# A change to a kernel

A Trainium2 kernel in raw Bass. Each change is traced through the code before it is run; then its result is given, and at the end why.

## The inputs

The reference program's inputs, by name, type and shape:

~~~text
x: float32 [2, 256, 256]
ctx_2048: float32 [2, 512, 256]
L0_attn_W_q: float32 [256, 256]
L0_attn_W_kv: float32 [256, 256]
L0_attn_W_o: float32 [256, 256]
L0_xattn_wq: float32 [256, 2048]
L0_xattn_wk: float32 [256, 512]
L0_xattn_wv: float32 [256, 512]
L0_xattn_wo: float32 [2048, 256]
L0_xattn_wk_ctx: float32 [256, 512]
L0_xattn_wv_ctx: float32 [256, 512]
L0_xattn_q_norm_w: float32 [128]
L0_xattn_k_norm_w: float32 [128]
L0_ffn_w_gate: float32 [1024, 256]
L0_ffn_w_up: float32 [1024, 256]
L0_ffn_w_down: float32 [256, 1024]
~~~

## The kernel

This version passes the check below. Parts that the changes do not touch are left out, as marked.

~~~python
from contextlib import ExitStack
import concourse.bass as bass
from concourse import mybir
F32 = mybir.dt.float32
F32R = mybir.dt.float32r
F16 = mybir.dt.float16
BF16 = mybir.dt.bfloat16
F8 = mybir.dt.float8e4
U32 = mybir.dt.uint32
I32 = mybir.dt.int32
ALU = mybir.AluOpType
ACT = mybir.ActivationFunctionType
AX = mybir.AxisListType
P = 128
B, L, D, T = 2, 256, 256, 512
SH, SD = 16, 16
NH, NKV, HD = 16, 4, 128
REP = NH // NKV
F = 1024
MXB = 32
TT = B * L // P
KD = D // P
CT = T // P
KT = CT + L // P
NG = B * NKV
W = 512
UNITS = [(kt, qb) for kt in range(KT) for qb in range(2) if kt < KT - 1 or qb == 1]
NU = len(UNITS)
PBUF, SBANKS, LAG = 4, 3, 2
VW = HD + 1
WSCALE = 256.0
RMS_EPS, LN_EPS = 1e-6, 1e-5
EXPONENT = 0x7F800000
LIMIT = 60.0
CTX0, WKC, WVC, CTX1, WK, WV, WQ, WO, FFN = 0, 1, 2, 3, 4, 5, 6, 10, 14
CHUNKS = 20
RING = 3
ACT_SPLITS = WQ + 2
ITEMS = B * CT + TT
# ... lines 40 to 59 left out
            order.append(("split", c))
    return order + [("q_turn", 0), ("q_turn", 1)]
SPLIT_AT = dict(zip((0, 2, 5, 6, 8, 10), range(ACT_SPLITS, FFN)))
QUANTISE_AT = {(1 + k // 6, (0, 4, 5, 7, 8, 10)[k % 6]): divmod(k, 4) for k in range(24)}
FFN_TURN_AT = {(1, 10): 0, (2, 10): 1, (3, 0): 2, (3, 10): 3, (4, 10): 4, (5, 0): 5}
FFN_AT = {
    (4, 9): [("norm", 0, 0, 0)], (4, 10): [("quantise_x", 0, 0, 0)],
    (5, 0): [("norm", 1, 0, 0)], (5, 1): [("quantise_x", 1, 0, 0)],
    (5, 3): [("turn_x", 0, 0, 6)], (5, 4): [("gate_up", 0, 0, 7)], (5, 10): [("gate_up", 0, 1, 7)],
    (6, 0): [("gate_up", 0, 2, 6)], (6, 3): [("gate_up", 0, 3, 6)], (6, 4): [("turn_x", 1, 0, 7)],
    (6, 5): [("silu", 0, 0, 0)], (6, 7): [("quantise_i", 0, 0, 0)], (6, 10): [("turn_i", 0, 0, 7)],
    (7, 0): [("down", 0, 0, 6)], (7, 1): [("gate_up", 1, 0, 7), ("finish", 0, 0, 6)], (7, 2): [("gate_up", 1, 1, 6)],
    (7, 3): [("gate_up", 1, 2, 7)], (7, 4): [("gate_up", 1, 3, 6)],
    (7, 5): [("silu", 1, 0, 0)], (7, 7): [("quantise_i", 1, 0, 0)], (7, 9): [("turn_i", 1, 0, 6)], (7, 10): [("down", 1, 0, 6), ("finish", 1, 0, 6)],
}
FFN_LAST = [("norm", 2, 0, 0), ("norm", 3, 0, 0), ("quantise_x", 2, 0, 0), ("turn_x", 2, 0, 4), ("quantise_x", 3, 0, 0)]
FFN_LAST += [("gate_up", 2, c, c) for c in range(4)]
FFN_LAST += [("silu", 2, 0, 0), ("turn_x", 3, 0, 3)]
FFN_LAST += [("gate_up", 3, c, 4 + c) for c in range(4)]
FFN_LAST += [("silu", 3, 0, 4), ("quantise_i", 2, 0, 0), ("turn_i", 2, 0, 0), ("down", 2, 0, 1), ("quantise_i", 3, 0, 4),
             ("finish", 2, 0, 1), ("turn_i", 3, 0, 2), ("down", 3, 0, 3), ("finish", 3, 0, 3)]
def decoder_layer(nc, a, out):
    with ExitStack() as ctx:
        def sb(name, shape, dt):
            return ctx.enter_context(nc.sbuf_tensor(name, shape, dt))
        def sem(name):
            return ctx.enter_context(nc.semaphore(name))
        table = sb("table", [P, 3 * P], F32)
        ident, wqn, wkn = (table[:, m * P:(m + 1) * P] for m in range(3))
        ones = sb("ones", [P, P], F32)
        ident_b = sb("ident_b", [P, P], BF16)
        causal_b = sb("causal_b", [P, P], BF16)
        rope = sb("rope", [P, 4, 256], F32)
        small = sb("small", [P, 448], F32)
        shift = small[:, 0:1]
        bound = small[:, 1:4]
        minus_half = small[:, 4:8]
# ... lines 97 to 99 left out
        mean_var = small[:, 208:212].rearrange("p (i c) -> p i c", i=2)
        rowsum = small[:, 212:220]
        block_w = [small[:, o:o + 32] for o in (228, 260, 292)]
        block_a = [small[:, o:o + 32] for o in (352, 384, 416)]
        rms_in = small[:, 324:340].rearrange("p (i c) -> p i c", i=4)
        ring = sb("ring", [P, RING, 1024], F32)
        pair = sb("pair", [P, FFN, 2, 1024], F16)
        x_tok = sb("x_tok", [P, TT, D], F32)
        x1 = sb("x1", [P, TT, D], F32)
# ... lines 109 to 118 left out
        o_pair = sb("o_pair", [P, 2, 1024], F16)
        scratch = sb("scratch", [P, 11008], F32)
        tail = scratch[:, 5120:11008]
        p_f = scratch[:, 0:PBUF * W].rearrange("p (i n) -> p i n", i=PBUF)
        o_tok = scratch[:, 2048:3072].rearrange("p (q h d) -> p q h d", q=2, h=REP)
# ... lines 124 to 140 left out
        silu = (tail[:, 0:1024], ring[:, 0])
        up = tail[:, 1024:2048]
        y8 = tail[:, 2048:2304].bitcast(F8)
        clipped = tail[:, 2304:2816].bitcast(BF16)
        iq = tail[:, 2816:3840].bitcast(BF16).rearrange("p (i n) -> p i n", i=2)
        iq_t = tail[:, 3840:4864].bitcast(BF16).rearrange("p (i k n) -> p i k n", i=2, k=F // P)
        xq = tail[:, 4864:5120].bitcast(BF16).rearrange("p (i n) -> p i n", i=2)
# ... lines 148 to 151 left out
        ps = ctx.enter_context(nc.psum_tensor("ps", [P, 8, W], F32))
        def scores_bank(u):
            return ps[:, u % SBANKS]
        def o_place(qb, h):
            return (3 + qb, h) if h < 3 else (5, qb)
        def o_slots(bank):
            slots = 3 if bank < 5 else 2
            return ps[:, bank, 0:slots * VW].rearrange("p (c e) -> p c e", c=slots)
        def half16(bank):
            return bank.bitcast(BF16)
        S = {n: sem(n) for n in (
# ... lines 163 to 174 left out
        block = ctx.enter_context(nc.Block())
        def ring_arrived(eng, c):
            eng.wait_ge(ring_in[c % RING], 16 * (c // RING + 1))
# ... lines 178 to 194 left out
        def _(sp):
            sp.dma_start(w_in[:, 0], a["w_q"].rearrange("(t p) i -> p t i", p=P)).then_inc(S["d_w_in"], 16)
            sp.dma_start(w_in[:, 1], a["w_kv"].rearrange("(t p) i -> p t i", p=P)).then_inc(S["d_w_in"], 16)
            for c in range(CHUNKS):
                if c >= RING:
                    prev = c - RING
                    if prev < FFN:
                        sp.wait_ge(S["split_low"], prev + 1)
                    else:
                        sp.wait_ge(S["w_quantised"], prev - FFN + 1)
                src = chunk_source(c)
                sp.dma_start(ring[:, c % RING].rearrange("p (k n) -> p k n", k=src.shape[1]), src)\
                    .then_inc(ring_in[c % RING], 16)
            for tt in range(TT):
                sp.wait_ge(S["y_done"], tt + 1)
                sp.dma_start(out.rearrange("(t p) n -> p t n", p=P)[:, tt, :], x1[:, tt, :]).then_inc(S["d_out"], 16)
            sp.wait_ge(S["d_out"], 16 * TT)
        @block.gpsimd
        def _(pool):
            pool.memset(ones[:], 1.0).then_inc(S["pool_consts"], 1)
            pool.memset(minus_half, -0.5).then_inc(S["pool_consts"], 1)
            pool.memset(values_in[:, :, :, HD:VW], 1.0).then_inc(S["pool_consts"], 1)
            pool.wait_ge(S["pool_consts"], 2)
            ln = [0]
            def ln_inverse():
                i = ln[0]
                ln[0] += 1
                var = mean_var[:, i % 2, 1:2]
                pool.wait_ge(S["ln_stats"], i + 1)
                pool.tensor_scalar(var, var, LN_EPS, None, ALU.add).then_inc(S["ln_var"], 1)
                pool.wait_ge(S["ln_var"], i + 1)
                pool.tensor_tensor(var, var, minus_half[:, 0:1], ALU.pow).then_inc(S["ln_inv"], 1)
            def rms_inverse(i, slot, k):
                pool.wait_ge(S[k + "_sum"], i + 1)
                pool.tensor_scalar(rms[:, slot, 0:4], rms_in[:, slot, :], 1.0 / HD, RMS_EPS * WSCALE ** 2,
                                   ALU.mult, ALU.add).then_inc(S[k + "_var"], 1)
                pool.wait_ge(S[k + "_var"], i + 1)
                pool.tensor_tensor(rms[:, slot, 0:4], rms[:, slot, 0:4], minus_half, ALU.pow)\
                    .then_inc(S[k + "_inv"], 1)
            def q_half(j):
                scale_heads(j, 2 + j % 2, "q", j % 2, j + 1)
            def scale_heads(i, slot, k, buf, roped):
                rms_inverse(i, slot, k)
                pool.wait_ge(S[k + "_roped"], i + 1)
                if roped:
                    pool.tensor_tensor(rot_a[:, buf], rot_a[:, buf], rot_b[:, buf], ALU.add).then_inc(S[k + "_added"], 1)
                    pool.wait_ge(S[k + "_added"], roped)
                pool.wait_ge(S[k + "_inv"], i + 1)
                u = rot_a[:, buf].rearrange("p (h d) -> p h d", h=REP)
                pool.tensor_tensor(u, u, rms[:, slot, 0:4].unsqueeze(2).broadcast_to([P, 4, HD]), ALU.mult)\
                    .then_inc(S[k + "_scaled"], 1)
            for what, i in order:
                if what == "norm":
                    ln_inverse()
                elif what == "kv_scale":
                    _, _, seq, _ = item_place(i)
                    scale_heads(i, i % 2, "k", i % 2, i - B * CT + 1 if seq else 0)
                elif what == "q_scale":
                    q_half(i)
            def split_high(c):
                ring_arrived(pool, c)
                pool.tensor_scalar(pair[:, c, 0], ring[:, c % RING], WSCALE, 0.0, ALU.mult, ALU.add)\
                    .then_inc(S["split_high_p"], 1)
            def ffn(what, tt, c, bank):
                if what in ("norm", "finish"):
                    ln_inverse()
            for n in range(NG):
                for t in range(NU):
                    if n + 1 < NG and t in (3, 4):
                        q_half(2 * (n + 1) + t - 3)
                    if n == 0 and t in SPLIT_AT:
                        split_high(SPLIT_AT[t])
                    for step in FFN_AT.get((n, t), ()):
                        ffn(*step)
            for step in FFN_LAST:
                ffn(*step)
        @block.scalar
        def _(act):
            act.dma_start(dft, a["dft"]).then_inc(S["d_dft"], 16)
# ... lines 274 to 278 left out
            act.dma_start(rope_in, a["rope"]).then_inc(S["d_table"], 16)
            act.dma_start(x_tok[:], a["x"].rearrange("(t p) n -> p t n", p=P)).then_inc(S["d_x"], 16)
            def take_projection(i, k, bank, buf):
                act.wait_ge(S[k + "_projected"], i + 1)
                act.copy(rot_in[:, buf], bank)
                act.activation(squares[:, buf], bank, ACT.Square).then_inc(S[k + "_out"], 1)
            def q_take(j):
                if j >= 2:
                    act.wait_ge(S["q_roped"], j - 1)
                else:
                    act.wait_ge(S["k_roped"], ITEMS + j - 1)
                take_projection(j, "q", ps[:, 6 + j % 2], j % 2)
            def q_high(j):
                n, half = j // 2, j % 2
                act.wait_ge(S["q_turned"], j + 1)
                if n >= 2:
                    act.wait_ge(S["scored"], (n - 1) * NU)
                act.copy(qt[:, n % 2, 0, half * W:(half + 1) * W], ps[:, 6]).then_inc(S["q_high"], 1)
# ... lines 297 to 344 left out
            def probs(u):
                act.wait_ge(S["scored"], u + 1)
                if u >= PBUF:
                    act.wait_ge(S["pv_done"], u - PBUF + 1)
                act.activation(p_f[:, u % PBUF], scores_bank(u), ACT.Exp, bias=shift, scale=HD ** -0.5)\
                    .then_inc(S["exp_done"], 1)
            def o_high(n):
                act.wait_ge(S["o_turned"], n + 1)
                if n >= 1:
                    act.wait_ge(S["wo_done"], n)
                act.copy(o_pair[:, 0], ps[:, 6:8].rearrange("p c n -> p (c n)")).then_inc(S["o_high"], 1)
            def ffn_take(f):
                act.wait_ge(S["ffn_turned"], f + 1)
                src = half16(ps[:, 7])
                if f < 4:
                    act.copy(w_gate_up_t[:, :, f * W:(f + 1) * W], src.rearrange("p (k n) -> p k n", k=KD))\
                        .then_inc(S["ffn_turn_out"], 1)
                else:
                    act.copy(w_down_t[:, :, (f - 4) * P:(f - 3) * P], src.rearrange("p (k n) -> p k n", k=F // P))\
                        .then_inc(S["ffn_turn_out"], 1)
            def ffn(what, tt, c, bank):
                if what == "turn_x":
                    act.wait_ge(S["xq_turned"], tt + 1)
                    if tt >= 2:
                        act.wait_ge(S["gate_up_done"], 4 * (tt - 1))
                    act.copy(xq_t[:, tt % 2].rearrange("p k n -> p (k n)"), half16(ps[:, bank])[:, 0:256])\
                        .then_inc(S["xq_out"], 1)
                elif what == "silu":
                    gate = silu[tt % 2]
                    if tt < 2:
                        act.wait_ge(S["gate_up_copied"], 4 * (tt + 1))
                        act.activation(gate, gate, ACT.Silu).then_inc(S["silu_done"], 1)
                    else:
                        act.wait_ge(S["gate_up_done"], 4 * (tt + 1))
                        act.wait_ge(S["i_quantised"], tt - 1)
                        act.activation(gate.rearrange("p (c n) -> p c n", c=4), ps[:, bank:bank + 4, 0:256], ACT.Silu)\
                            .then_inc(S["silu_done"], 1)
                elif what == "turn_i":
                    act.wait_ge(S["iq_turned"], tt + 1)
                    if tt >= 2:
                        act.wait_ge(S["down_done"], tt - 1)
                    act.copy(iq_t[:, tt % 2].rearrange("p k n -> p (k n)"), half16(ps[:, bank])).then_inc(S["iq_out"], 1)
            act.wait_ge(S["consts"], 1)
            for n in range(NG):
                for t in range(NU):
                    probs(n * NU + t)
                    if n + 1 < NG and t in (2, 3):
                        q_take(2 * (n + 1) + t - 2)
                    if n >= 1 and t == 6:
                        o_high(n - 1)
                    if n + 1 < NG and t in (7, 9):
                        q_high(2 * (n + 1) + (t - 7) // 2)
                    if (n, t) in FFN_TURN_AT:
                        ffn_take(FFN_TURN_AT[n, t])
                    for step in FFN_AT.get((n, t), ()):
                        ffn(*step)
            o_high(NG - 1)
            for step in FFN_LAST:
                ffn(*step)
        @block.vector
        def _(dve):
            count = {}
            def step(ins, name):
                count[name] = count.get(name, 0) + 1
                ins.then_inc(S[name], 1)
                dve.wait_ge(S[name], count[name])
# ... lines 411 to 424 left out
            def split_low(c, high, scale):
                dst, h = pair[:, c, 1], pair[:, c, 0]
                ring_arrived(dve, c)
                if c < ACT_SPLITS:
                    dve.wait_ge(S["split_high"], high)
                else:
                    dve.wait_ge(S["split_high_p"], high)
                dve.scalar_tensor_tensor(out=dst, in0=ring[:, c % RING], scalar=scale, in1=h,
                                         op0=ALU.mult, op1=ALU.subtract).then_inc(S["split_low"], 1)
# ... lines 434 to 447 left out
            def layer_norm(src, bank, dst, y, done):
                norm_stats(src, bank, y)
                norm_scale(ln[0] - 1, src if bank is None else y, dst, done)
            def heads(v):
                return v.rearrange("p (h c d) -> p h c d", h=4, c=2)
# ... lines 453 to 476 left out
            def q_rotate(j):
                if j >= 2:
                    dve.wait_ge(S["q_turned"], j - 1)
                else:
                    dve.wait_ge(S["k_turned"], ITEMS + j - 1)
                rotate(j, "q", 2 + j % 2, j % 2, 0, j % 2)
            def q_low(j):
                n, half = j // 2, j % 2
                dve.wait_ge(S["q_high"], j + 1)
                cols = slice(half * W, (half + 1) * W)
                dve.tensor_tensor(qt[:, n % 2, 1, cols], ps[:, 6], qt[:, n % 2, 0, cols], ALU.subtract)\
                    .then_inc(S["q_low"], 1)
            for what, i in order:
# ... lines 490 to 512 left out
                        def re_im(v, part):
                            return v.rearrange("p (t a n) -> p t a n", t=2, a=2)[:, :, part]
# ... lines 515 to 542 left out
                elif what == "kv_turn":
                    b, kt, _, _ = item_place(i)
                    dve.wait_ge(S["k_high"], i + 1)
                    dve.tensor_tensor(kt_l[:, b, :, kt * P:(kt + 1) * P], ps[:, 4 + i % 2].rearrange("p (g n) -> p g n", g=NKV),
                                      kt_h[:, b, :, kt * P:(kt + 1) * P], ALU.subtract).then_inc(S["k_low"], 1)
                elif what == "q_scale":
                    q_rotate(i)
                elif what == "q_turn":
                    q_low(i)
            def drain(n):
                dve.wait_ge(S["pv_done"], (n + 1) * NU)
                if n >= 1:
                    dve.wait_ge(S["o_turned"], n)
                for bank in (3, 4, 5):
                    o = o_slots(bank)
                    slots = o.shape[1]
                    inverse = rowsum[:, (bank - 3) * 3:(bank - 3) * 3 + slots]
                    dst = o_tok[:, bank - 3, 0:3] if bank < 5 else o_tok[:, :, 3]
                    step(dve.reciprocal(inverse, o[:, :, HD]), "recip")
                    dve.tensor_tensor(dst, o[:, :, 0:HD], inverse.unsqueeze(2).broadcast_to([P, slots, HD]), ALU.mult)\
                        .then_inc(S["drained"], 1)
            def o_low(n):
                dve.wait_ge(S["o_high"], n + 1)
                dve.tensor_tensor(o_pair[:, 1], ps[:, 6:8].rearrange("p c n -> p (c n)"), o_pair[:, 0], ALU.subtract)\
                    .then_inc(S["o_low"], 1)
            def add_heads(n):
                b = n // NKV
                dve.wait_ge(S["wo_done"], n + 1)
                if n % NKV:
                    dve.wait_ge(S["attn_added"], n)
                res = x1[:, 2 * b:2 * b + 2].rearrange("p t n -> p (t n)")
                dve.scalar_tensor_tensor(out=res, in0=ps[:, 7], scalar=WSCALE ** -2, in1=res, op0=ALU.mult, op1=ALU.add)\
                    .then_inc(S["attn_added"], 1)
            def blocks(v):
                return v.rearrange("p (n e) -> p n e", e=MXB)
            def block_exponents(block, src, nb, name, inv_exp, scale):
                top, inv, sc = (v[:, 0:nb] for v in block)
                step(dve.tensor_reduce(top, blocks(src), AX.X, ALU.max, apply_absolute_value=True), name)
                step(dve.tensor_scalar(top, top, 2.0 ** -100, None, ALU.max), name)
                step(dve.tensor_scalar(top.bitcast(U32), top.bitcast(U32), EXPONENT, None, ALU.bitwise_and), name)
                dve.tensor_scalar(inv.bitcast(I32), top.bitcast(I32), -1.0, float((254 + inv_exp) << 23), ALU.mult, ALU.add)
                step(dve.tensor_scalar(sc, top, scale, None, ALU.mult), name)
            def per_block(v, nb):
                return v[:, 0:nb].unsqueeze(2).broadcast_to([P, nb, MXB])
# ... lines 587 to 603 left out
                    step(dve.tensor_scalar(y, y, 6.0, -6.0, ALU.min, ALU.max), name)
                    dve.tensor_tensor(blocks(w_quant), blocks(y), per_block(block_w[2], 32), ALU.mult)\
                        .then_inc(S["w_quantised"], 1)
            def quantise_activation(src, n, dst, done):
                nb, name = n // MXB, "x_quant_step"
                block_exponents(block_a, src, nb, name, -4, 16.0)
                step(dve.tensor_tensor(blocks(y8[:, 0:n]), blocks(src), per_block(block_a[1], nb), ALU.mult, saturate=False), name)
                step(dve.tensor_scalar(clipped[:, 0:n], y8[:, 0:n], 7.5 / 64, -7.5 / 64, ALU.min, ALU.max), name)
                dve.tensor_tensor(blocks(dst), blocks(clipped[:, 0:n]), per_block(block_a[2], nb), ALU.mult)\
                    .then_inc(S[done], 1)
            def ffn(what, tt, c, bank):
                if what == "norm":
                    dve.wait_ge(S["attn_added"], (tt // 2 + 1) * NKV)
                    layer_norm(x1[:, tt], None, x_tok[:, tt], None, "normed")
                elif what == "quantise_x":
                    dve.wait_ge(S["normed"], TT + tt + 1)
                    if tt >= 2:
                        dve.wait_ge(S["xq_turned"], tt - 1)
                    quantise_activation(x_tok[:, tt], D, xq[:, tt % 2], "x_quantised")
                elif what == "gate_up" and tt < 2:
                    dve.wait_ge(S["gate_up_done"], 4 * tt + c + 1)
                    for dst, part in ((silu[tt % 2], 0), (up, 1)):
                        last = dve.tensor_copy(dst[:, c * 256:(c + 1) * 256], ps[:, bank, part * 256:(part + 1) * 256])
                    last.then_inc(S["gate_up_copied"], 1)
                elif what == "quantise_i":
                    dve.wait_ge(S["silu_done"], tt + 1)
                    gate = silu[tt % 2]
                    if tt < 2:
                        dve.wait_ge(S["gate_up_copied"], 4 * (tt + 1))
                        step(dve.tensor_tensor(gate, gate, up, ALU.mult), "gated")
                    else:
                        dve.wait_ge(S["iq_turned"], tt - 1)
                        inter = gate.rearrange("p (c n) -> p c n", c=4)
                        step(dve.tensor_tensor(inter, inter, ps[:, bank:bank + 4, 256:512], ALU.mult), "gated")
                    quantise_activation(gate, F, iq[:, tt % 2], "i_quantised")
                elif what == "finish":
                    dve.wait_ge(S["down_done"], tt + 1)
                    layer_norm(x_tok[:, tt], ps[:, bank, 0:256], x1[:, tt], y_tail[:, tt % 2], "y_done")
            for n in range(NG):
                for t in range(NU):
                    if n >= 1 and t == 2:
                        drain(n - 1)
                    if n + 1 < NG and t in (3, 4):
                        q_rotate(2 * (n + 1) + t - 3)
                    if n >= 1 and t == 6:
                        o_low(n - 1)
                    if (n, t) in QUANTISE_AT:
                        quantise_weight(*QUANTISE_AT[n, t])
                    if n == 0 and t in SPLIT_AT:
                        split_low(SPLIT_AT[t], SPLIT_AT[t] - ACT_SPLITS + 1, WSCALE)
                    if n >= 1 and t == 9:
                        add_heads(n - 1)
                    if n + 1 < NG and t in (7, 9):
                        q_low(2 * (n + 1) + (t - 7) // 2)
                    for job in FFN_AT.get((n, t), ()):
                        ffn(*job)
            n = NG - 1
            drain(n)
            o_low(n)
            add_heads(n)
            for job in FFN_LAST:
                ffn(*job)
        @block.tensor
        def _(pe):
            free = {bank: None for bank in range(8)}
            def take(bank):
                if free[bank] is not None:
                    pe.wait_ge(S[free[bank][0]], free[bank][1])
            def three(dst, lhs, rhs, start, stop):
                pe.matmul(dst, lhs[0], rhs[0], start=start, stop=False)
                pe.matmul(dst, lhs[0], rhs[1], start=False, stop=False)
                return pe.matmul(dst, lhs[1], rhs[0], start=False, stop=stop)
            def chunk(slot, k):
                return [pair[:, slot, s, k * W:(k + 1) * W] for s in (0, 1)]
            def q_project(j):
                n, half = j // 2, j % 2
                b, g = divmod(n, NKV)
                take(6 + j % 2)
                pe.wait_ge(S["split_low"], WQ + g + 1)
                t0 = (2 * b + half) * P
                for k in range(KD):
                    last = three(ps[:, 6 + j % 2], [x1_pair[:, s, k, t0:t0 + P] for s in (0, 1)], chunk(WQ + g, k), k == 0, k == KD - 1)
                last.then_inc(S["q_projected"], 1)
                free[6 + j % 2] = ("q_out", j + 1)
            def q_turn(j):
                take(6)
                pe.wait_ge(S["q_scaled"], j + 1)
                for h in range(REP):
                    last = pe.transpose(ps[:, 6, h * P:(h + 1) * P], rot_a[:, j % 2, h * P:(h + 1) * P], ident)
                last.then_inc(S["q_turned"], 1)
                free[6] = ("q_low", j + 1)
# ... lines 695 to 788 left out
            def scores(u):
# ... lines 790 to 793 left out
                elif u == 0:
                    pe.wait_ge(S["k_out"], ITEMS)
                    pe.wait_ge(S["v_out"], ITEMS)
                if u % NU == 0:
                    pe.wait_ge(S["q_low"], 2 * n + 2)
                    pe.wait_ge(S["k_low"], ITEMS)
                keys = [k[:, b, g, kt * P:(kt + 1) * P] for k in (kt_h, kt_l)]
                masked = kt - CT == qb
# ... lines 802 to 806 left out
            def values(u):
                n, (kt, qb) = u // NU, UNITS[u % NU]
                b, g = divmod(n, NKV)
                pe.wait_ge(S["exp_done"], u + 1)
                if u == 0:
                    pe.wait_ge(S["pool_consts"], 3)
                if n >= 1 and kt == 0:
                    pe.wait_ge(S["drained"], 3 * n)
                for h in range(REP):
                    bank, slot = o_place(qb, h)
                    last = pe.matmul(ps[:, bank, slot * VW:(slot + 1) * VW], p_f[:, u % PBUF, h * P:(h + 1) * P],
                                     values_in[:, b * KT + kt, g, :], start=(kt == 0 and slot == 0),
                                     stop=((bank, kt, slot) in ((3, KT - 2, 2), (4, KT - 1, 2), (5, KT - 1, 1))))
                last.then_inc(S["pv_done"], 1)
            def o_turn(n):
                take(6)
                take(7)
                pe.wait_ge(S["drained"], 3 * (n + 1))
                for qb in range(2):
                    for h in range(REP):
                        last = pe.transpose(ps[:, 6 + qb, h * P:(h + 1) * P], o_tok[:, qb, h, :], ident)
                last.then_inc(S["o_turned"], 1)
                free[6] = free[7] = ("o_low", n + 1)
            def project_heads(n):
                g = n % NKV
                take(7)
                pe.wait_ge(S["o_low"], n + 1)
                pe.wait_ge(S["split_low"], WO + g + 1)
                for qb in range(2):
                    for h in range(REP):
                        cols = slice(qb * W + h * P, qb * W + (h + 1) * P)
                        last = three(ps[:, 7, qb * 256:(qb + 1) * 256], [o_pair[:, s, cols] for s in (0, 1)],
                                     [pair[:, WO + g, s, h * 256:(h + 1) * 256] for s in (0, 1)], h == 0, h == REP - 1)
                last.then_inc(S["wo_done"], 1)
                free[7] = ("attn_added", n + 1)
            def ffn_turn(f):
                take(7)
                pe.wait_ge(S["w_quantised"], f + 1)
                bank = half16(ps[:, 7])
                for t in range(8):
                    src = ((t % 4) * 256 + (t // 4) * P) if f < 4 else t * P
                    last = pe.transpose(bank[:, t * P:(t + 1) * P], w_quant[:, src:src + P], ident_b[:])
                last.then_inc(S["ffn_turned"], 1)
                free[7] = ("ffn_turn_out", f + 1)
            def ffn(what, tt, c, bank):
                if what == "turn_x":
                    take(bank)
                    pe.wait_ge(S["x_quantised"], tt + 1)
                    for k in range(KD):
                        last = pe.transpose(half16(ps[:, bank])[:, k * P:(k + 1) * P], xq[:, tt % 2, k * P:(k + 1) * P], ident_b[:])
                    last.then_inc(S["xq_turned"], 1)
                    free[bank] = ("xq_out", tt + 1)
                elif what == "gate_up":
                    take(bank)
                    pe.wait_ge(S["xq_out"], tt + 1)
                    pe.wait_ge(S["ffn_turn_out"], 4)
                    for k in range(KD):
                        columns = w_gate_up_t[:, k].rearrange("p (m n) -> p m n", m=2)[:, :, c * 256:(c + 1) * 256]
                        last = pe.matmul(ps[:, bank].rearrange("p (m n) -> p m n", m=2), xq_t[:, tt % 2, k], columns,
                                         start=(k == 0), stop=(k == KD - 1))
                    last.then_inc(S["gate_up_done"], 1)
                    free[bank] = ("gate_up_copied", 4 * tt + c + 1) if tt < 2 else ("gated", tt + 1)
                elif what == "turn_i":
                    take(bank)
                    pe.wait_ge(S["i_quantised"], tt + 1)
                    for k in range(F // P):
                        last = pe.transpose(half16(ps[:, bank])[:, k * P:(k + 1) * P], iq[:, tt % 2, k * P:(k + 1) * P], ident_b[:])
                    last.then_inc(S["iq_turned"], 1)
                    free[bank] = ("iq_out", tt + 1)
                elif what == "down":
                    take(bank)
                    pe.wait_ge(S["iq_out"], tt + 1)
                    pe.wait_ge(S["ffn_turn_out"], 6)
                    for k in range(F // P):
                        last = pe.matmul(ps[:, bank, 0:256], iq_t[:, tt % 2, k], w_down_t[:, k], start=(k == 0), stop=(k == F // P - 1))
                    last.then_inc(S["down_done"], 1)
                    free[bank] = ("residual", TT + tt + 1)
            for n in range(NG):
                for t in range(NU):
# ... lines 886 to 890 left out
                        values(u - LAG)
                    if n + 1 < NG and t == 1:
                        q_project(2 * (n + 1))
                    if n >= 1 and t == 5:
                        o_turn(n - 1)
                    if n >= 1 and t == 7:
                        project_heads(n - 1)
                    if n + 1 < NG and t in (6, 8):
                        q_turn(2 * (n + 1) + (t - 6) // 2)
                    if (n, t) in FFN_TURN_AT:
                        ffn_turn(FFN_TURN_AT[n, t])
                    for step in FFN_AT.get((n, t), ()):
                        ffn(*step)
            for u in range(NG * NU - LAG, NG * NU):
                values(u)
            o_turn(NG - 1)
            project_heads(NG - 1)
            for bank in range(6):
                free[bank] = ("exp_done", NG * NU) if bank < SBANKS else ("drained", 3 * NG)
            for step in FFN_LAST:
                ffn(*step)
def _tables(np):
    i = np.arange(P)
    ident = np.eye(P, dtype=np.float32)
# ... lines 915 to 934 left out
def kernel(**inputs):
# ... lines 936 to 939 left out
    ident, rope, dft, idft, tri = _tables(np)
    norm = [np.broadcast_to(g[f"L0_xattn_{n}_norm_w"], (P, HD)) for n in "qk"]
# ... lines 942 to 951 left out
    aps = {k[3:]: nc.dram_tensor(k, v.shape, mybir.dt.from_np(v.dtype), kind="ExternalInput").ap() for k, v in arrays.items()}
    out = nc.dram_tensor("out_dram", (B * L, D), F32, kind="ExternalOutput").ap()
# ... lines 954 to 957 left out
~~~

## The check

Each version is built for the chip and then run in the instruction-level simulator with its race detector on. The run must end, and the outputs must be finite and agree with the reference within bounds. A version can fail by a data race, a semaphore race, a deadlock, NaN or inf, wrong values, a read of memory that it has not written, or a refusal by the build. The simulator fills memory that was never written with NaN and refuses most reads of bytes that still belong to an earlier tile.

## Change 1, to the kernel above

~~~diff
--- before.py
+++ after.py
@@ -60,24 +60,30 @@
             order.append(("split", c))
     return order + [("q_turn", 0), ("q_turn", 1)]
 SPLIT_AT = dict(zip((0, 2, 5, 6, 8, 10), range(ACT_SPLITS, FFN)))
-QUANTISE_AT = {(1 + k // 6, (0, 4, 5, 7, 8, 10)[k % 6]): divmod(k, 4) for k in range(24)}
-FFN_TURN_AT = {(1, 10): 0, (2, 10): 1, (3, 0): 2, (3, 10): 3, (4, 10): 4, (5, 0): 5}
+QUANTISE_AT = dict(zip(
+    [(1, t) for t in (0, 4, 5, 7, 8, 10)] + [(2, t) for t in (0, 4, 5, 7, 8)] + [(3, t) for t in (0, 4, 5, 7, 8, 10)]
+    + [(4, t) for t in (0, 4, 5, 7, 8, 9)] + [(5, 1)], (divmod(k, 4) for k in range(24))))
+FFN_TURN_AT = {(2, 0): 0, (3, 0): 1, (3, 3): 2, (4, 0): 3, (5, 0): 4, (5, 3): 5}
 FFN_AT = {
-    (4, 9): [("norm", 0, 0, 0)], (4, 10): [("quantise_x", 0, 0, 0)],
-    (5, 0): [("norm", 1, 0, 0)], (5, 1): [("quantise_x", 1, 0, 0)],
-    (5, 3): [("turn_x", 0, 0, 6)], (5, 4): [("gate_up", 0, 0, 7)], (5, 10): [("gate_up", 0, 1, 7)],
-    (6, 0): [("gate_up", 0, 2, 6)], (6, 3): [("gate_up", 0, 3, 6)], (6, 4): [("turn_x", 1, 0, 7)],
-    (6, 5): [("silu", 0, 0, 0)], (6, 7): [("quantise_i", 0, 0, 0)], (6, 10): [("turn_i", 0, 0, 7)],
-    (7, 0): [("down", 0, 0, 6)], (7, 1): [("gate_up", 1, 0, 7), ("finish", 0, 0, 6)], (7, 2): [("gate_up", 1, 1, 6)],
-    (7, 3): [("gate_up", 1, 2, 7)], (7, 4): [("gate_up", 1, 3, 6)],
-    (7, 5): [("silu", 1, 0, 0)], (7, 7): [("quantise_i", 1, 0, 0)], (7, 9): [("turn_i", 1, 0, 6)], (7, 10): [("down", 1, 0, 6), ("finish", 1, 0, 6)],
+    (4, 10): [("norm", 0, 0, 0)], (5, 0): [("quantise_x", 0, 0, 0)], (5, 4): [("turn_x", 0, 0, 7)],
+    (5, 5): [("norm", 1, 0, 0)], (5, 8): [("quantise_x", 1, 0, 0)],
+    (6, 0): [("gate_up", 0, 0, 6)], (6, 3): [("gate_up", 0, 1, 6)], (6, 4): [("gate_up", 0, 2, 7)],
+    (7, 0): [("gate_up", 0, 3, 6)], (7, 1): [("turn_x", 1, 0, 7), ("silu", 0, 0, 0)], (7, 2): [("gate", 0, 0, 0), ("gate_up", 1, 0, 6)],
+    (7, 3): [("gate_up", 1, 1, 7)], (7, 4): [("gate_up", 1, 2, 6), ("quantise_i", 0, 0, 0)],
+    (7, 7): [("turn_i", 0, 0, 6)], (7, 8): [("gate_up", 1, 3, 6)], (7, 9): [("silu", 1, 0, 0), ("down", 0, 0, 6)],
+    (7, 10): [("finish", 0, 0, 6)],
 }
-FFN_LAST = [("norm", 2, 0, 0), ("norm", 3, 0, 0), ("quantise_x", 2, 0, 0), ("turn_x", 2, 0, 4), ("quantise_x", 3, 0, 0)]
-FFN_LAST += [("gate_up", 2, c, c) for c in range(4)]
-FFN_LAST += [("silu", 2, 0, 0), ("turn_x", 3, 0, 3)]
-FFN_LAST += [("gate_up", 3, c, 4 + c) for c in range(4)]
-FFN_LAST += [("silu", 3, 0, 4), ("quantise_i", 2, 0, 0), ("turn_i", 2, 0, 0), ("down", 2, 0, 1), ("quantise_i", 3, 0, 4),
-             ("finish", 2, 0, 1), ("turn_i", 3, 0, 2), ("down", 3, 0, 3), ("finish", 3, 0, 3)]
+FFN_LAST = [
+    [("gate", 1, 0, 0)],
+    [("quantise_i", 1, 0, 0)],
+    [("norm", 2, 0, 0)],
+    [("norm", 3, 0, 0), ("quantise_x", 2, 0, 0), ("turn_x", 2, 0, 0), ("turn_i", 1, 0, 4), ("quantise_x", 3, 0, 0)]
+    + [("gate_up", 2, c, c) for c in range(4)]
+    + [("turn_x", 3, 0, 6), ("down", 1, 0, 5), ("silu", 2, 0, 0), ("finish", 1, 0, 5), ("gate", 2, 0, 0)]
+    + [("gate_up", 3, c, 4 + c) for c in range(4)]
+    + [("silu", 3, 0, 4), ("quantise_i", 2, 0, 0), ("gate", 3, 0, 4), ("turn_i", 2, 0, 0), ("quantise_i", 3, 0, 4),
+       ("down", 2, 0, 1), ("finish", 2, 0, 1), ("turn_i", 3, 0, 2), ("down", 3, 0, 3), ("finish", 3, 0, 3)],
+]
 def decoder_layer(nc, a, out):
     with ExitStack() as ctx:
         def sb(name, shape, dt):
@@ -90,7 +96,7 @@
         ident_b = sb("ident_b", [P, P], BF16)
         causal_b = sb("causal_b", [P, P], BF16)
         rope = sb("rope", [P, 4, 256], F32)
-        small = sb("small", [P, 448], F32)
+        small = sb("small", [P, 480], F32)
         shift = small[:, 0:1]
         bound = small[:, 1:4]
         minus_half = small[:, 4:8]
@@ -100,7 +106,8 @@
         mean_var = small[:, 208:212].rearrange("p (i c) -> p i c", i=2)
         rowsum = small[:, 212:220]
         block_w = [small[:, o:o + 32] for o in (228, 260, 292)]
-        block_a = [small[:, o:o + 32] for o in (352, 384, 416)]
+        block_i = [small[:, o:o + 32] for o in (352, 384, 416)]
+        block_x = [small[:, o:o + 8] for o in (448, 456, 464)]
         rms_in = small[:, 324:340].rearrange("p (i c) -> p i c", i=4)
         ring = sb("ring", [P, RING, 1024], F32)
         pair = sb("pair", [P, FFN, 2, 1024], F16)
@@ -266,8 +273,9 @@
                         split_high(SPLIT_AT[t])
                     for step in FFN_AT.get((n, t), ()):
                         ffn(*step)
-            for step in FFN_LAST:
-                ffn(*step)
+            for steps in FFN_LAST:
+                for step in steps:
+                    ffn(*step)
         @block.scalar
         def _(act):
             act.dma_start(dft, a["dft"]).then_inc(S["d_dft"], 16)
@@ -348,14 +356,15 @@
                     act.wait_ge(S["pv_done"], u - PBUF + 1)
                 act.activation(p_f[:, u % PBUF], scores_bank(u), ACT.Exp, bias=shift, scale=HD ** -0.5)\
                     .then_inc(S["exp_done"], 1)
-            def o_high(n):
-                act.wait_ge(S["o_turned"], n + 1)
-                if n >= 1:
-                    act.wait_ge(S["wo_done"], n)
-                act.copy(o_pair[:, 0], ps[:, 6:8].rearrange("p c n -> p (c n)")).then_inc(S["o_high"], 1)
+            def o_high(n, qb):
+                i = 2 * n + qb
+                act.wait_ge(S["o_turned"], i + 1)
+                if i >= 2:
+                    act.wait_ge(S["wo_done"], i - 1)
+                act.copy(o_pair[:, 0, qb * W:(qb + 1) * W], ps[:, 6 + qb]).then_inc(S["o_high"], 1)
             def ffn_take(f):
                 act.wait_ge(S["ffn_turned"], f + 1)
-                src = half16(ps[:, 7])
+                src = half16(ps[:, 6])
                 if f < 4:
                     act.copy(w_gate_up_t[:, :, f * W:(f + 1) * W], src.rearrange("p (k n) -> p k n", k=KD))\
                         .then_inc(S["ffn_turn_out"], 1)
@@ -387,20 +396,24 @@
             act.wait_ge(S["consts"], 1)
             for n in range(NG):
                 for t in range(NU):
+                    if n + 1 < NG and t == 10:
+                        q_high(2 * (n + 1) + 1)
                     probs(n * NU + t)
                     if n + 1 < NG and t in (2, 3):
                         q_take(2 * (n + 1) + t - 2)
-                    if n >= 1 and t == 6:
-                        o_high(n - 1)
-                    if n + 1 < NG and t in (7, 9):
-                        q_high(2 * (n + 1) + (t - 7) // 2)
+                    if n >= 1 and t in (6, 7):
+                        o_high(n - 1, t - 6)
+                    if n + 1 < NG and t == 8:
+                        q_high(2 * (n + 1))
                     if (n, t) in FFN_TURN_AT:
                         ffn_take(FFN_TURN_AT[n, t])
                     for step in FFN_AT.get((n, t), ()):
                         ffn(*step)
-            o_high(NG - 1)
-            for step in FFN_LAST:
-                ffn(*step)
+            for qb in range(2):
+                o_high(NG - 1, qb)
+            for steps in FFN_LAST:
+                for step in steps:
+                    ffn(*step)
         @block.vector
         def _(dve):
             count = {}
@@ -549,29 +562,29 @@
                     q_rotate(i)
                 elif what == "q_turn":
                     q_low(i)
-            def drain(n):
-                dve.wait_ge(S["pv_done"], (n + 1) * NU)
+            def drain(n, bank):
+                k = (3, 5, 4).index(bank)
+                dve.wait_ge(S["pv_done"], n * NU + (NU - 2 if bank == 3 else NU))
                 if n >= 1:
-                    dve.wait_ge(S["o_turned"], n)
-                for bank in (3, 4, 5):
-                    o = o_slots(bank)
-                    slots = o.shape[1]
-                    inverse = rowsum[:, (bank - 3) * 3:(bank - 3) * 3 + slots]
-                    dst = o_tok[:, bank - 3, 0:3] if bank < 5 else o_tok[:, :, 3]
-                    step(dve.reciprocal(inverse, o[:, :, HD]), "recip")
-                    dve.tensor_tensor(dst, o[:, :, 0:HD], inverse.unsqueeze(2).broadcast_to([P, slots, HD]), ALU.mult)\
-                        .then_inc(S["drained"], 1)
-            def o_low(n):
-                dve.wait_ge(S["o_high"], n + 1)
-                dve.tensor_tensor(o_pair[:, 1], ps[:, 6:8].rearrange("p c n -> p (c n)"), o_pair[:, 0], ALU.subtract)\
-                    .then_inc(S["o_low"], 1)
-            def add_heads(n):
-                b = n // NKV
-                dve.wait_ge(S["wo_done"], n + 1)
+                    dve.wait_ge(S["o_turned"], 2 * n)
+                o = o_slots(bank)
+                slots = o.shape[1]
+                inverse = rowsum[:, k * 3:k * 3 + slots] if k < 2 else rowsum[:, 5:8]
+                dst = o_tok[:, bank - 3, 0:3] if bank < 5 else o_tok[:, :, 3]
+                step(dve.reciprocal(inverse, o[:, :, HD]), "recip")
+                dve.tensor_tensor(dst, o[:, :, 0:HD], inverse.unsqueeze(2).broadcast_to([P, slots, HD]), ALU.mult)\
+                    .then_inc(S["drained"], 1)
+            def o_low(n, qb):
+                dve.wait_ge(S["o_high"], 2 * n + qb + 1)
+                cols = slice(qb * W, (qb + 1) * W)
+                dve.tensor_tensor(o_pair[:, 1, cols], ps[:, 6 + qb], o_pair[:, 0, cols], ALU.subtract).then_inc(S["o_low"], 1)
+            def add_heads(n, qb, bank):
+                i, b = 2 * n + qb, n // NKV
+                dve.wait_ge(S["wo_done"], i + 1)
                 if n % NKV:
-                    dve.wait_ge(S["attn_added"], n)
-                res = x1[:, 2 * b:2 * b + 2].rearrange("p t n -> p (t n)")
-                dve.scalar_tensor_tensor(out=res, in0=ps[:, 7], scalar=WSCALE ** -2, in1=res, op0=ALU.mult, op1=ALU.add)\
+                    dve.wait_ge(S["attn_added"], i - 1)
+                res = x1[:, 2 * b + qb]
+                dve.scalar_tensor_tensor(out=res, in0=ps[:, bank, 0:256], scalar=WSCALE ** -2, in1=res, op0=ALU.mult, op1=ALU.add)\
                     .then_inc(S["attn_added"], 1)
             def blocks(v):
                 return v.rearrange("p (n e) -> p n e", e=MXB)
@@ -604,65 +617,84 @@
                     step(dve.tensor_scalar(y, y, 6.0, -6.0, ALU.min, ALU.max), name)
                     dve.tensor_tensor(blocks(w_quant), blocks(y), per_block(block_w[2], 32), ALU.mult)\
                         .then_inc(S["w_quantised"], 1)
-            def quantise_activation(src, n, dst, done):
+            def activation_exponents(block, src, n):
+                block_exponents(block, src, n // MXB, "x_quant_step", -4, 16.0)
+            def round_activation(block, src, n, dst, done):
                 nb, name = n // MXB, "x_quant_step"
-                block_exponents(block_a, src, nb, name, -4, 16.0)
-                step(dve.tensor_tensor(blocks(y8[:, 0:n]), blocks(src), per_block(block_a[1], nb), ALU.mult, saturate=False), name)
+                step(dve.tensor_tensor(blocks(y8[:, 0:n]), blocks(src), per_block(block[1], nb), ALU.mult, saturate=False), name)
                 step(dve.tensor_scalar(clipped[:, 0:n], y8[:, 0:n], 7.5 / 64, -7.5 / 64, ALU.min, ALU.max), name)
-                dve.tensor_tensor(blocks(dst), blocks(clipped[:, 0:n]), per_block(block_a[2], nb), ALU.mult)\
+                dve.tensor_tensor(blocks(dst), blocks(clipped[:, 0:n]), per_block(block[2], nb), ALU.mult)\
                     .then_inc(S[done], 1)
             def ffn(what, tt, c, bank):
                 if what == "norm":
-                    dve.wait_ge(S["attn_added"], (tt // 2 + 1) * NKV)
+                    dve.wait_ge(S["attn_added"], 2 * NKV * (tt // 2 + 1) - 1 + tt % 2)
                     layer_norm(x1[:, tt], None, x_tok[:, tt], None, "normed")
                 elif what == "quantise_x":
                     dve.wait_ge(S["normed"], TT + tt + 1)
                     if tt >= 2:
                         dve.wait_ge(S["xq_turned"], tt - 1)
-                    quantise_activation(x_tok[:, tt], D, xq[:, tt % 2], "x_quantised")
+                    activation_exponents(block_x, x_tok[:, tt], D)
+                    round_activation(block_x, x_tok[:, tt], D, xq[:, tt % 2], "x_quantised")
                 elif what == "gate_up" and tt < 2:
                     dve.wait_ge(S["gate_up_done"], 4 * tt + c + 1)
                     for dst, part in ((silu[tt % 2], 0), (up, 1)):
                         last = dve.tensor_copy(dst[:, c * 256:(c + 1) * 256], ps[:, bank, part * 256:(part + 1) * 256])
                     last.then_inc(S["gate_up_copied"], 1)
-                elif what == "quantise_i":
+                elif what == "gate":
                     dve.wait_ge(S["silu_done"], tt + 1)
                     gate = silu[tt % 2]
                     if tt < 2:
                         dve.wait_ge(S["gate_up_copied"], 4 * (tt + 1))
                         step(dve.tensor_tensor(gate, gate, up, ALU.mult), "gated")
                     else:
-                        dve.wait_ge(S["iq_turned"], tt - 1)
                         inter = gate.rearrange("p (c n) -> p c n", c=4)
                         step(dve.tensor_tensor(inter, inter, ps[:, bank:bank + 4, 256:512], ALU.mult), "gated")
-                    quantise_activation(gate, F, iq[:, tt % 2], "i_quantised")
+                    activation_exponents(block_i, gate, F)
+                elif what == "quantise_i":
+                    if tt >= 2:
+                        dve.wait_ge(S["iq_turned"], tt - 1)
+                    round_activation(block_i, silu[tt % 2], F, iq[:, tt % 2], "i_quantised")
                 elif what == "finish":
                     dve.wait_ge(S["down_done"], tt + 1)
                     layer_norm(x_tok[:, tt], ps[:, bank, 0:256], x1[:, tt], y_tail[:, tt % 2], "y_done")
             for n in range(NG):
                 for t in range(NU):
+                    if n >= 1 and t == 0:
+                        drain(n - 1, 3)
+                    if n >= 2 and t == 0:
+                        add_heads(n - 2, 1, 7)
                     if n >= 1 and t == 2:
-                        drain(n - 1)
+                        drain(n - 1, 5)
+                        drain(n - 1, 4)
                     if n + 1 < NG and t in (3, 4):
                         q_rotate(2 * (n + 1) + t - 3)
-                    if n >= 1 and t == 6:
-                        o_low(n - 1)
+                    if n >= 1 and t in (6, 7):
+                        o_low(n - 1, t - 6)
+                    if n >= 1 and t == 9:
+                        add_heads(n - 1, 0, 7)
+                    if n + 1 < NG and t in (8, 10):
+                        q_low(2 * (n + 1) + (t - 8) // 2)
                     if (n, t) in QUANTISE_AT:
                         quantise_weight(*QUANTISE_AT[n, t])
                     if n == 0 and t in SPLIT_AT:
                         split_low(SPLIT_AT[t], SPLIT_AT[t] - ACT_SPLITS + 1, WSCALE)
-                    if n >= 1 and t == 9:
-                        add_heads(n - 1)
-                    if n + 1 < NG and t in (7, 9):
-                        q_low(2 * (n + 1) + (t - 7) // 2)
                     for job in FFN_AT.get((n, t), ()):
                         ffn(*job)
+            def last_steps(k):
+                for job in FFN_LAST[k]:
+                    ffn(*job)
             n = NG - 1
-            drain(n)
-            o_low(n)
-            add_heads(n)
-            for job in FFN_LAST:
-                ffn(*job)
+            add_heads(n - 1, 1, 7)
+            for bank in (3, 5, 4):
+                drain(n, bank)
+            last_steps(0)
+            o_low(n, 0)
+            o_low(n, 1)
+            last_steps(1)
+            add_heads(n, 0, 6)
+            last_steps(2)
+            add_heads(n, 1, 7)
+            last_steps(3)
         @block.tensor
         def _(pe):
             free = {bank: None for bank in range(8)}
@@ -794,8 +826,8 @@
                 elif u == 0:
                     pe.wait_ge(S["k_out"], ITEMS)
                     pe.wait_ge(S["v_out"], ITEMS)
-                if u % NU == 0:
-                    pe.wait_ge(S["q_low"], 2 * n + 2)
+                if kt == 0:
+                    pe.wait_ge(S["q_low"], 2 * n + qb + 1)
                     pe.wait_ge(S["k_low"], ITEMS)
                 keys = [k[:, b, g, kt * P:(kt + 1) * P] for k in (kt_h, kt_l)]
                 masked = kt - CT == qb
@@ -811,43 +843,40 @@
                 if u == 0:
                     pe.wait_ge(S["pool_consts"], 3)
                 if n >= 1 and kt == 0:
-                    pe.wait_ge(S["drained"], 3 * n)
+                    pe.wait_ge(S["drained"], 3 * n if qb else 3 * n - 1)
                 for h in range(REP):
                     bank, slot = o_place(qb, h)
                     last = pe.matmul(ps[:, bank, slot * VW:(slot + 1) * VW], p_f[:, u % PBUF, h * P:(h + 1) * P],
                                      values_in[:, b * KT + kt, g, :], start=(kt == 0 and slot == 0),
                                      stop=((bank, kt, slot) in ((3, KT - 2, 2), (4, KT - 1, 2), (5, KT - 1, 1))))
                 last.then_inc(S["pv_done"], 1)
-            def o_turn(n):
+            def o_turn(n, qb):
+                take(6 + qb)
+                pe.wait_ge(S["drained"], 3 * n + 2 + qb)
+                for h in range(REP):
+                    last = pe.transpose(ps[:, 6 + qb, h * P:(h + 1) * P], o_tok[:, qb, h, :], ident)
+                last.then_inc(S["o_turned"], 1)
+                free[6 + qb] = ("o_low", 2 * n + qb + 1)
+            def project_heads(n, qb, bank):
+                g = n % NKV
+                take(bank)
+                pe.wait_ge(S["o_low"], 2 * n + qb + 1)
+                pe.wait_ge(S["split_low"], WO + g + 1)
+                for h in range(REP):
+                    cols = slice(qb * W + h * P, qb * W + (h + 1) * P)
+                    last = three(ps[:, bank, 0:256], [o_pair[:, s, cols] for s in (0, 1)],
+                                 [pair[:, WO + g, s, h * 256:(h + 1) * 256] for s in (0, 1)], h == 0, h == REP - 1)
+                last.then_inc(S["wo_done"], 1)
+                free[bank] = ("attn_added", 2 * n + qb + 1)
+            def ffn_turn(f):
                 take(6)
-                take(7)
-                pe.wait_ge(S["drained"], 3 * (n + 1))
-                for qb in range(2):
-                    for h in range(REP):
-                        last = pe.transpose(ps[:, 6 + qb, h * P:(h + 1) * P], o_tok[:, qb, h, :], ident)
-                last.then_inc(S["o_turned"], 1)
-                free[6] = free[7] = ("o_low", n + 1)
-            def project_heads(n):
-                g = n % NKV
-                take(7)
-                pe.wait_ge(S["o_low"], n + 1)
-                pe.wait_ge(S["split_low"], WO + g + 1)
-                for qb in range(2):
-                    for h in range(REP):
-                        cols = slice(qb * W + h * P, qb * W + (h + 1) * P)
-                        last = three(ps[:, 7, qb * 256:(qb + 1) * 256], [o_pair[:, s, cols] for s in (0, 1)],
-                                     [pair[:, WO + g, s, h * 256:(h + 1) * 256] for s in (0, 1)], h == 0, h == REP - 1)
-                last.then_inc(S["wo_done"], 1)
-                free[7] = ("attn_added", n + 1)
-            def ffn_turn(f):
-                take(7)
                 pe.wait_ge(S["w_quantised"], f + 1)
-                bank = half16(ps[:, 7])
+                bank = half16(ps[:, 6])
                 for t in range(8):
                     src = ((t % 4) * 256 + (t // 4) * P) if f < 4 else t * P
                     last = pe.transpose(bank[:, t * P:(t + 1) * P], w_quant[:, src:src + P], ident_b[:])
                 last.then_inc(S["ffn_turned"], 1)
-                free[7] = ("ffn_turn_out", f + 1)
+                free[6] = ("ffn_turn_out", f + 1)
             def ffn(what, tt, c, bank):
                 if what == "turn_x":
                     take(bank)
@@ -891,24 +920,27 @@
                         values(u - LAG)
                     if n + 1 < NG and t == 1:
                         q_project(2 * (n + 1))
-                    if n >= 1 and t == 5:
-                        o_turn(n - 1)
-                    if n >= 1 and t == 7:
-                        project_heads(n - 1)
-                    if n + 1 < NG and t in (6, 8):
-                        q_turn(2 * (n + 1) + (t - 6) // 2)
+                    if n >= 1 and t in (5, 6):
+                        o_turn(n - 1, t - 5)
+                    if n + 1 < NG and t in (7, 9):
+                        q_turn(2 * (n + 1) + (t - 7) // 2)
+                    if n >= 1 and t in (8, 10):
+                        project_heads(n - 1, (t - 8) // 2, 7)
                     if (n, t) in FFN_TURN_AT:
                         ffn_turn(FFN_TURN_AT[n, t])
                     for step in FFN_AT.get((n, t), ()):
                         ffn(*step)
             for u in range(NG * NU - LAG, NG * NU):
                 values(u)
-            o_turn(NG - 1)
-            project_heads(NG - 1)
             for bank in range(6):
                 free[bank] = ("exp_done", NG * NU) if bank < SBANKS else ("drained", 3 * NG)
-            for step in FFN_LAST:
-                ffn(*step)
+            for qb in range(2):
+                o_turn(NG - 1, qb)
+            for qb in range(2):
+                project_heads(NG - 1, qb, 6 + qb)
+            for steps in FFN_LAST:
+                for step in steps:
+                    ffn(*step)
 def _tables(np):
     i = np.arange(P)
     ident = np.eye(P, dtype=np.float32)
~~~

### Trace

1. Hunks in order.
- QUANTISE_AT, FFN_TURN_AT, FFN_AT, FFN_LAST: new schedule; FFN_LAST becomes four sub-lists; new job "gate".
- `small` 448→480; `block_a` split into `block_i` (352, 384, 416) and `block_x` (448, 456, 464, width 8).
- Pool: flattens the new FFN_LAST.
- ACT: `o_high` per half `qb`; `ffn_take` reads bank 6 instead of 7; `q_high` at t=8 and, before `probs`, at t=10.
- DVE: `drain` per bank in order 3, 5, 4; `o_low` and `add_heads` per half; quantisation split into exponents and rounding.
- PE: `scores` waits `q_low` per half; `values` waits `drained` per half; `o_turn`, `project_heads` per half; `ffn_turn` on bank 6.

2. Constants: CT=4, KT=6, NU=11, t=2kt+qb, t=10 is (5,1). QUANTISE_AT has 6+5+6+6+1=24 slots. FFN_LAST keeps one order for all engines, though DVE interleaves `o_low`/`add_heads`.

3. Drain. `dve.wait_ge(S["pv_done"], n * NU + (NU - 2 if bank == 3 else NU))`: bank 3 holds qb 0 heads 0-2, whose last unit is t=8, the 9th increment; NU-2=9. Later units write banks 4 and 5 only, so no bank is shared with the reader. `drained` runs 3n+1 (bank 3), +2 (bank 5), +3 (bank 4). `values` for qb 0 writes banks 3 and 5 and waits 3n-1, both drained for n-1; qb 1 waits 3n. `o_turn(n,0)` needs `o_tok[:,0,0:3]` and `o_tok[:,:,3]`: 3n+2 covers them. Slices of `rowsum` are 0:3, 3:5, 5:8, disjoint. `o_tok` reuse waits `o_turned` 2n, both halves of n-1. This place holds for the first (n=0), middle and last n.

4. Is `o_pair` overwritten early? For i=2n+qb, `o_high` waits `wo_done` i-1, which is `project_heads(n-1, qb)`, the reader of that half. `o_low` waits `o_high` i+1 before writing its half. `add_heads` waits `attn_added` i-1, the earlier add to the same `x1[:, 2 * b + qb]`. Norm tt waits 7, 8, 15, 16: exactly the adds (3,0), (3,1), (7,0), (7,1). DVE reaches norm 0 at (4,10) after the add at (4,9), and norm 1 at (5,5) after the add at (5,0). No gap there.

5. Banks 6 and 7 for a middle n: bank 6 goes q_project t=1 (released by q_out, ACT t=2), o_turn t=5 (o_low, DVE t=6), q_turn t=7 (q_high ACT t=8, q_low DVE t=8), q_turn t=9 (ACT t=10, DVE t=10). Bank 7: o_turn t=6 (o_low DVE t=7), project t=8 (add DVE t=9), project t=10 (add at (n+1,0)). The odd `q_project` call is in left-out lines; in a slot up to t=3, where ACT takes its result, its `take(7)` waits a count DVE supplies at (n,0).

6. Can ACT's `q_high` before `probs` at t=10 lock up? It needs PE's q_turn at t=9, which needs q_low from DVE t=8 and `exp_done` only through unit 7 in `values(u - LAG)`. ACT has issued probs 9 by then. DVE at t=8 needs ACT at t=8 and PE at t=7. The dependencies run forward, so no cycle. `scores` at kt=0 needs q_low 2n+1, then 2n+2, which DVE produced at (n-1,8) and (n-1,10). The query operand line of `scores` is left out.

7. Weight turns. `w_quantised` reaches 1..6 at (1,7), (2,4), (3,0), (3,8), (4,5), (5,1). Turns are at (2,0), (3,0), (3,3), (4,0), (5,0), (5,3), each later. `w_quant` is written in the last part; its guard is left out. The tight case is f=2 at DVE (3,0) against turn f=1 at PE (3,0): that turn needs `take(6)`, q_low of DVE (2,10), already done, so a wait there would be met. At (5,3) `take(6)` waits q_out 13, from ACT (5,2); o_turn at (5,5) waits ffn_turn_out 6. Where `quantise_weight` keeps its intermediate is not printed; quantise_x 0 now runs between its parts at (4,9) and (5,1), and nothing printed shows a shared byte.

8. FFN in the loop. turn_x 0 at (5,4), bank 7: q_out 14 from ACT (5,3), xq ready from (5,0). gate_up 0 at (6,0) and (6,3) on bank 6, (6,4) on 7, (7,0) on 6; copies follow in the same slots, before q_project (6,1) and o_turn (6,5), (6,6). turn_x 1 at (7,1) takes bank 7 after attn_added 12 at DVE (7,0). gate_up 1: bank 6 at (7,2), 7 at (7,3), 6 at (7,4), 6 at (7,8). turn_i 0 at (7,7) takes bank 6 after o_low 13 at DVE (7,6). down 0 at (7,9) takes it after copied 8.

9. Is the single `up` overwritten by tt=1? DVE runs `("gate", 0, 0, 0)` ahead of `("gate_up", 1, 0, 6)` in (7,2), and `step(..., "gated")` waits before the copy. `silu[1]` is `ring[:, 0]`, first written there; the last weight chunk was quantised at (5,1). `block_i` holds tt=0 from (7,2) to quantise_i 0 at (7,4), while the x jobs use `block_x`, so it survives. `block_x` ends at 472 within 480; 256/32=8 columns suffice.

10. Tail. PE: o_turn(7,0) takes bank 6 after residual 5, from finish 0 at (7,10); o_turn(7,1) takes 7 after attn_added 14, DVE's first act after the loop. DVE drains to 24, runs gate 1 (silu 1 issued at ACT (7,9)), then both `o_low`. project_heads go to 6 and 7, matching `add_heads(n, 0, 6)` and `(n, 1, 7)`. ACT issues both `o_high` before its FFN_LAST jobs.

11. FFN_LAST banks: turn_x 2 on 0 (exp_done 88); turn_i 1 on 4 and down 1 on 5 (drained 24); turn_x 3 on 6 (attn_added 15). gate_up 3 takes 4 (iq_out 2), 5 (residual 6, finish 1), 6 (xq_out 4), 7 (attn_added 16). Finish 1 needs only down 1, which precedes gate_up 3 on PE, so it is not circular. ACT's turn_x 3 comes before silu 2 and needs gate_up_done 8, already past. `block_i` goes gate 1, quantise_i 1, gate 2, quantise_i 2, gate 3, quantise_i 3. silu 2 waits i_quantised 1 and silu 3 waits 2, the readers of each gate buffer. turn_i 2, down 2, turn_i 3, down 3 use banks 0-3 after gated 3. `iq` reuse waits iq_turned 1 and 2. Pool and DVE share the order norm 2, norm 3, finish 1, 2, 3.

12. Weighing. GpSimd gains no PSUM operand. The Trainium skill's PSUM page states that two engines on one bank and quadrant collide; every new bank 6 or 7 handover is gated by `take`. The riskiest new access is the early bank 3 drain, closed by the 9-increment `pv_done` wait and `3 * n - 1` in `values`. What remains is hidden aliasing of the weight quantiser's intermediate. The forecast is a pass.

Verdict before the run: it passes the check (chance of passing: 85 in 100).

### Result

The version passed the check.

## Why change 1 passed

A near version failed with a data race:

~~~text
RaceCondition: Single-core race (core 0)
READ(scratch) without proper synchronization with prior op WRITE(scratch) which is DVE instruction #359, but this READ is only synchronized with DVE instructions through #356.
Prior Instruction I-1746 : DVE TensorCopy out=[dt.float32@scratch_set+6144:[[11008, 128], [1, 256]]] in=[dt.float32@ps_set+3328:[[4096, 128], [1, 256]]]  update:S[gate_up_copied]++1
Current Instruction I-1749 : DVE TensorTensor wait:S[gate_up_copied]>=4 out=[dt.float32@scratch_set+5120:[[11008, 128], [1, 1024]]] in=[dt.float32@scratch_set+5120:[[11008, 128], [1, 1024]], dt.float32@scratch_set+6144:[[11008, 128], [1, 1024]]] op=AluOpType.mult  update:S[gated]++1
~~~

From that version to this one:

~~~diff
--- before.py
+++ after.py
@@ -69,5 +69,5 @@
     (5, 5): [("norm", 1, 0, 0)], (5, 8): [("quantise_x", 1, 0, 0)],
     (6, 0): [("gate_up", 0, 0, 6)], (6, 3): [("gate_up", 0, 1, 6)], (6, 4): [("gate_up", 0, 2, 7)],
-    (7, 0): [("gate_up", 0, 3, 6)], (7, 1): [("turn_x", 1, 0, 7), ("silu", 0, 0, 0)], (7, 2): [("gate_up", 1, 0, 6), ("gate", 0, 0, 0)],
+    (7, 0): [("gate_up", 0, 3, 6)], (7, 1): [("turn_x", 1, 0, 7), ("silu", 0, 0, 0)], (7, 2): [("gate", 0, 0, 0), ("gate_up", 1, 0, 6)],
     (7, 3): [("gate_up", 1, 1, 7)], (7, 4): [("gate_up", 1, 2, 6), ("quantise_i", 0, 0, 0)],
     (7, 7): [("turn_i", 0, 0, 6)], (7, 8): [("gate_up", 1, 3, 6)], (7, 9): [("silu", 1, 0, 0), ("down", 0, 0, 6)],
~~~

The weakest place is `up`, a single buffer shared by both tiles, while `silu[tt % 2]` has two. In (7,2) DVE meets `("gate", 0, 0, 0)` and then `("gate_up", 1, 0, 6)`. The gate waits `gate_up_copied` >= 4, exactly tile 0's four copies. It then runs inside `step(..., "gated")`, which makes DVE wait for the product before the next copy may write `up`.

The near version swaps those two jobs. The copy of tile 1 into `up[:, 0:256]` is then issued first. Its increment is the fifth, but the gate still waits only for 4. The message fits: the TensorCopy reads `ps_set+3328`, which is 6*512+256, the second part of bank 6. It writes `scratch_set+6144`, which is 5120+1024, the start of `up`. The TensorTensor `wait:S[gate_up_copied]>=4` reads 1024 columns from there, ordered through DVE #356, not #359. Beyond the race, program order would put tile 1's 256 columns into tile 0's product (not run).

The deciding rule is from the code and the message: a wait or an explicit drain must cover the last write before a read. The Trainium skill's VectorE page adds that the pipeline drain does not make a same-engine read after write safe.

In the kernel before this change `quantise_i` 0, which held the gated product, ran at (6,7), ahead of tile 1's first copy at (7,1).

On a chip. No chip run of this version is shown, and a pass in the simulator leaves that open.

The trace in hindsight. The forecast was right. Step 9 decided it: it asked whether tile 1 overwrites the single `up`, and closed the question with the order in (7,2) and the `"gated"` step, the very order that separates the two versions. Step 12 ranked the early bank 3 drain as the riskiest access, although its wait for 9 increments holds; the near run points to `up`. Steps 5 and 8 lean on the odd `q_project` call, and step 7 on the intermediate of `quantise_weight`, all left out. In the simulator the pass settles those doubts: no lock-up and no reported overlap there.

To carry over. When a schedule table moves a consumer next to the following tile's producer, check each buffer that is not doubled: the consumer must come first on its engine and finish before the overwrite, and a wait or an explicit drain must cover every write that it reads; a larger count after the overwrite would end the race but still read the next tile's data.
